# A change to a kernel

A Trainium2 kernel in raw Bass. Each change is traced through the code before it is run; then its result is given, and at the end why.

## The inputs

From the reference program:

~~~python
kernel_name = 'mk_gnn_preln_d1_gnn_r16_8da1f6'
~~~

The reference program's inputs, by name, type and shape:

~~~text
x: float32 [6250, 64]
src: int32 [206250]
dst: int32 [206250]
edge_attr_64: float32 [206250, 64]
L0_gnn_enc_node_w: float32 [64, 64]
L0_gnn_enc_node_b: float32 [64]
L0_gnn_enc_edge_w: float32 [64, 64]
L0_gnn_enc_edge_b: float32 [64]
L0_gnn_ln_g: float32 [4, 64]
L0_gnn_ln_b: float32 [4, 64]
L0_gnn_mlp1_w: float32 [4, 64, 128]
L0_gnn_mlp1_b: float32 [4, 128]
L0_gnn_mlp_ln_g: float32 [4, 128]
L0_gnn_mlp_ln_b: float32 [4, 128]
L0_gnn_mlp2_w: float32 [4, 128, 64]
L0_gnn_mlp2_b: float32 [4, 64]
L0_gnn_t: float32 [4]
~~~

## The kernel

This version passes the check below. Parts that the changes do not touch are left out, as marked.

~~~python
import concourse.bass as bass
from concourse import mybir
from contextlib import ExitStack
N_NODES = 6250
N_EDGES = 206250
C = 64
BANK = 512
C2 = 2 * C
LAYERS = 4
P = 128
STREAMS = 4
LANES = 32
N = 256
W = 2 * N
BLOCKS = N // LANES
CHUNKS = 202
PAIRS = CHUNKS // 2
N2 = 2 * N
W2 = 2 * W
QUADS = CHUNKS // 4
SLOT_PAIRS = (QUADS + 1, QUADS)
assert CHUNKS % 4 == 2
QUARTER = CHUNKS * N
EDGE_ROWS = STREAMS * QUARTER
COLS = EDGE_ROWS // P
assert COLS * P == EDGE_ROWS and EDGE_ROWS >= N_EDGES
RUN = N2 + 1
TRACK = 4 * RUN
EDGE_COLS = W2 + N2 // 2
LEAD = 3
TILES = -(-N_NODES // P)
GROUP = 7
GROUPS = TILES // GROUP
assert GROUPS * GROUP == TILES
WIDTHS = (4, 7, 7, 7, 7, 7, 6, 4)
NODE_GROUPS = len(WIDTHS)
FIRST = tuple(sum(WIDTHS[:i]) for i in range(NODE_GROUPS))
assert sum(WIDTHS) == TILES and max(WIDTHS) <= GROUP
FIND = 512
FIND_BLOCKS = EDGE_ROWS // FIND
SEEK = TILES + 2
assert FIND_BLOCKS * FIND == EDGE_ROWS
PIECES = 6
TARGETS = 3
EMPTY_ROW = EDGE_ROWS
MERGED_ROW = EDGE_ROWS + 1
STATE_ROWS = MERGED_ROW + TARGETS
HEADS = 2 * LANES
TRACK_PARTS = 4
TRACK_ROWS = HEADS // TRACK_PARTS
EPS_MSG = 1e-7
EPS_LN = 1e-5
BIG = 1e38
def build_program(nc, x, src, dst, dst_blocks, few, ids, attr, enc_w, edge_w, w1, w2, rows, columns, final_row, consts, out):
    f32, bf16, i32 = mybir.dt.float32, mybir.dt.bfloat16, mybir.dt.int32
    ALU = mybir.AluOpType
    ACT = mybir.ActivationFunctionType
    AXIS = mybir.AxisListType
    ds = bass.ds
    table = nc.dram_tensor("node_table", (TILES * P, C), f32, kind="Internal").ap()
    state = nc.dram_tensor("edge_state", (STATE_ROWS, C2), f32, kind="Internal").ap()
    resets = nc.dram_tensor("resets", (P, COLS), bf16, kind="Internal").ap()
    edge_rows = nc.dram_tensor("edge_rows", (PAIRS, P, EDGE_COLS), f32, kind="Internal").ap()
    tracks = nc.dram_tensor("tracks", (HEADS * PAIRS * TRACK, 1), f32, kind="Internal").ap()
# ... lines 65 to 69 left out
    with ctx:
        def sb(name, shape, dt=f32):
            return ctx.enter_context(nc.sbuf_tensor(name, shape, dt))
        def sem(name):
            return ctx.enter_context(nc.semaphore(name))
# ... lines 75 to 109 left out
        find_tmp = sb("find_tmp", [P, 10, SEEK])
        place = sb("place", [P, 4, SEEK], i32)
        end_i = sb("end_i", [P, TILES], i32)
        head_tmp = sb("head_tmp", [P, 5, 2])
# ... lines 114 to 122 left out
        made_resets = [made_s[u][:, W2:EDGE_COLS].bitcast(bf16) for u in range(2)]
        idx_all = sb("idx_all", [P, CHUNKS * BLOCKS], i32)
        idx_s = [sb(f"idx_s{u}", [P, 2 * BLOCKS], i32) for u in range(2)]
        reset_s = [edges[u][:, W2:EDGE_COLS].bitcast(bf16) for u in range(2)]
# ... lines 127 to 164 left out
        psum = ctx.enter_context(nc.psum_tensor("psum", [P, 8 * BANK], f32))
# ... lines 166 to 211 left out
        weighted = sem("weighted")
        accumulated = sem("accumulated")
        rows_ready = sem("rows_ready")
        rows_stored = [sem(f"rows_stored{s}") for s in range(2)]
# ... lines 216 to 265 left out
        def wait(eng, s, count):
            if not (isinstance(count, int) and count <= 0):
                eng.wait_ge(s, count)
        def hold(eng, passed, s, count):
            if not (isinstance(count, int) and count <= 0):
                eng.wait_ge(s, count)
                eng.sem_inc(passed, 1)
        def chunk_quads(eng, layer, body, tail=2):
            for i in range(4):
                body(layer * CHUNKS + i, i, 0, i, False)
            with eng.Fori(1, (CHUNKS - tail) // 4) as j:
                for i in range(4):
                    body(layer * CHUNKS + 4 * j + i, 4 * j + i, j, i, False)
            for k in range(CHUNKS - tail, CHUNKS):
                body(layer * CHUNKS + k, k, k // 4, k % 4, k == CHUNKS - 1)
        def pair_quads(eng, layer, body, tail):
            for u in range(2):
                body(layer * CHUNKS + 2 * u, u, 0, u)
            with eng.Fori(1, (PAIRS - tail) // 2) as j:
                for u in range(2):
                    body(layer * CHUNKS + 4 * j + 2 * u, 2 * j + u, j, u)
            for m in range(PAIRS - tail, PAIRS):
                body(layer * CHUNKS + 2 * m, m, m // 2, m % 2)
        def variances(pairs):
            return pairs[:, :].rearrange("p (t m) -> p t m", m=2)[:, :, 1]
        def means(pairs):
            return pairs[:, :].rearrange("p (t m) -> p t m", m=2)[:, :, 0]
        def halves(columns):
            return columns.rearrange("p (q w) -> p q w", q=2)
        def pairs_before(layer, j, u):
            return SLOT_PAIRS[u] * layer + j
        def table_stores(layer):
            return 16 * (GROUPS + NODE_GROUPS * layer)
        def all_layers(eng, body):
            body(0)
            with eng.Fori(1, LAYERS) as layer:
                body(layer)
        def tiles(i, width):
            return slice(FIRST[i] * width, (FIRST[i] + WIDTHS[i]) * width)
        @block.sync
        def _(sp):
            def load_params(layer):
                sp.dma_start(w1_s[:, :], w1[layer]).then_inc(params_in, 16)
                sp.dma_start(w2_s[:, :], w2[layer]).then_inc(params_in, 16)
                sp.dma_start(rows_s[:, :], rows[layer]).then_inc(params_in, 16)
            def load_attr(m, u):
                wait(sp, product_done, 2 * m - 2)
                sp.dma_start(attr_s[u][:, :], attr[m]).then_inc(attr_in[u], 16)
            def load_resets(m, u):
                sp.dma_start(made_resets[u],
                             resets_v[m].unsqueeze(1).to_broadcast([STREAMS, LANES, N2])).then_inc(reset_in[u], 16)
            def store_products(m, j, u):
                sp.wait_ge(product_copied, 2 * m + 2)
                sp.wait_ge(reset_in[u], 16 * (j + 1))
                sp.dma_start(edge_rows[m], made_s[u][:, :]).then_inc(product_out[u], 16)
            def load_edges(m, u):
                sp.dma_start(edges[u][:, :], edge_rows[m]).then_inc(edges_in[u], 16)
# ... lines 323 to 346 left out
            for u in range(2):
                sp.wait_ge(product_out[u], 16)
                load_edges(u, u)
                load_resets(2 + u, u)
            with sp.Fori(0, GROUPS) as g:
                sp.wait_ge(enc["z"], g + 1)
                sp.dma_start(table_v[:, ds(g * GROUP, GROUP), :],
# ... lines 354 to 356 left out
            def layer_body(layer):
                def store_rows(n, m, u):
                    sp.wait_ge(rows_ready, n + 2)
                    sp.dma_start(state_v[m], rows_out[u][:, :]).then_inc(rows_stored[u], 16)
                def pair(n, m, j, u):
                    known = isinstance(j, int)
                    after = u if known and m + 2 >= PAIRS else m + 2
                    if isinstance(layer, int):
                        if not known or m + 2 < PAIRS:
                            sp.wait_ge(product_out[u], 16 * (j + 2))
                        if not known or m + LEAD + 1 < PAIRS:
                            load_resets(m + LEAD + 1, u)
                        if not known or m + LEAD < PAIRS:
                            store_products(m + LEAD, j + 1 + u, 1 - u)
                        if not known or m + LEAD + 2 < PAIRS:
                            load_attr(m + LEAD + 2, 1 - u)
                    sp.wait_ge(scanned, n + 2)
                    load_edges(after, u)
                    sp.dma_start(tracks_v[m], track[u][LANES:LANES + HEADS, :]).then_inc(track_stored[u], 16)
                    if not (isinstance(m, int) and m == 0):
                        store_rows(n - 2, m - 1, 1 - u)
                    if isinstance(m, int) and m == PAIRS - 1:
# ... lines 379 to 386 left out
            layer_body(0)
            with sp.Fori(1, LAYERS) as layer:
                load_params(layer)
                layer_body(layer)
# ... lines 391 to 406 left out
        def _(pool):
# ... lines 408 to 413 left out
            def layer_body(layer):
                hold(pool, pool_passed, table_out, table_stores(layer))
                def chunk(n, k, j, i, last):
                    u, st = i // 2, i % 2
                    if st == 0:
                        hold(pool, pool_passed, idx_ready, PAIRS * layer + (2 if isinstance(k, int) and k == 0 else 2 * j + u + 1))
                    for b in range(BLOCKS):
                        at = W * st + C * b
                        col = BLOCKS * st + b
                        pool.indirect_dma_start(
                            gathered[u][:, at:at + C], None, table,
                            bass.IndirectOffsetOnAxis(ap=idx_s[u][:, col:col + 1], axis=0)).then_inc(rows_in[i], 16)
                chunk_quads(pool, layer, chunk)
                for u in range(2):
                    hold(pool, pool_passed, track_stored[u], 16 * SLOT_PAIRS[u] * (layer + 1))
# ... lines 429 to 451 left out
        def _(pe):
            def products(n, j, u, st):
                if st == 0:
                    pe.wait_ge(attr_in[u], 16 * (j + 1))
                wait(pe, product_copied, n)
                for q in range(2):
                    for half in range(2):
                        at, col = N2 * half + N * st, P * (2 * q + half)
                        last = pe.matmul(made_ps[:, N * q:N * q + N], edgew_s[:, col:col + P], attr_s[u][:, at:at + N],
                                         start=(half == 0), stop=(half == 1))
                last.then_inc(product_done, 1)
            pe.wait_ge(const_in, 80)
            for n in range(4):
                products(n, 0, n // 2, n % 2)
            with pe.Fori(0, GROUPS) as g:
                hold(pe, pe_passed, enc["pre"], g + 1)
                for i in range(GROUP):
# ... lines 469 to 471 left out
                for i in range(GROUP):
                    last = pe.matmul(conv_ps[:, C * i:C * i + C], preT[:, P * i:P * i + P], encw_s[:, :],
                                     start=True, stop=True)
                last.then_inc(enc["mm"], 1)
            for n in range(4, 6):
                products(n, 1, 0, n % 2)
            pe.wait_ge(counted, SEEK)
            for i in range(2):
                pe.matmul(small_ps[:, TILES * i:TILES * i + TILES], down, found[:, i, 0:TILES], start=True, stop=False,
                          skip_group_check=True)
                last = pe.matmul(small_ps[:, TILES * i + 1:TILES * i + TILES], wrap, found[:, i, 0:TILES - 1], start=False,
                                 stop=True, skip_group_check=True)
            last.then_inc(shifted, 1)
            pe.wait_ge(end_ready, 1)
            def layer_body(layer):
                pe.wait_ge(mix_ready, layer + 1)
                hold(pe, pe_passed, params_in, 48 * (layer + 1))
                pe.matmul(small_ps[0:C + 1, 0:C2], mix[:, :], w1_s[:, :], start=True, stop=True).then_inc(mixed, 1)
                if isinstance(layer, int):
                    products(6, 1, 1, 0)
                    products(7, 1, 1, 1)
                    with pe.Fori(2, QUADS) as j:
                        for i in range(4):
                            products(4 * j + i, j, i // 2, i % 2)
                    for n in range(4 * QUADS, CHUNKS):
                        products(n, QUADS, 0, n % 2)
                pe.wait_ge(weights_ready, layer + 1)
                hold(pe, pe_passed, tail_ready, layer + 1)
                for i in range(6):
                    pe.matmul(tails_ps[:, P * i:P * i + P], tails[:, i:i + 1].to_broadcast([P, TARGETS]), ident,
                              start=True, stop=True)
                hold(pe, pe_passed, head_done, layer + 1)
                for q in range(2):
                    last = pe.matmul(heads_ps[:, HEADS * q:HEADS * q + HEADS],
                                     head_m[:, q:q + 1].to_broadcast([HEADS, TARGETS]), ident[0:HEADS, 0:HEADS],
                                     start=True, stop=True)
                last.then_inc(tail_ps, 1)
                def turn_pre(i):
                    n = layer * NODE_GROUPS + i
                    pe.wait_ge(pre_ready, n + 1)
                    hold(pe, pe_passed, preT_copied, n)
                    for j in range(WIDTHS[i]):
                        last = pe.transpose(preT_ps[0:C, P * j:P * j + P], pre[i % 2][:, C * j:C * j + C], ident)
                    last.then_inc(preT_done, 1)
                def hidden(i):
                    n = layer * NODE_GROUPS + i
                    pe.wait_ge(preT_copied, n + 1)
                    wait(pe, norm_ready, n)
                    for j in range(WIDTHS[i]):
                        last = pe.matmul(hid_ps[:, C2 * j:C2 * j + C2], preT[:, P * j:P * j + P], w1c_s[:, :],
                                         start=True, stop=True)
                    last.then_inc(hid_done, 1)
                def turn_norm(i):
                    n = layer * NODE_GROUPS + i
                    pe.wait_ge(norm_ready, n + 1)
                    hold(pe, pe_passed, normT_ready, n)
                    for j in range(WIDTHS[i]):
                        last = pe.transpose(normT_ps[:, P * j:P * j + P], norm[:, C2 * j:C2 * j + C2], ident)
                    last.then_inc(normT_done, 1)
                def conv(i):
                    n = layer * NODE_GROUPS + i
                    pe.wait_ge(normT_ready, n + 1)
                    wait(pe, h_added, n)
                    for j in range(WIDTHS[i]):
                        last = pe.matmul(conv_ps[:, C * j:C * j + C], normT[:, P * j:P * j + P], w2c_s[:, :],
                                         start=True, stop=True)
                    last.then_inc(conv_done, 1)
                for i in range(NODE_GROUPS + 2):
                    if i >= 2:
                        conv(i - 2)
                    if i < NODE_GROUPS:
                        turn_pre(i)
                        hidden(i)
                    if 1 <= i <= NODE_GROUPS:
                        turn_norm(i - 1)
            all_layers(pe, layer_body)
        @block.scalar
        def _(act):
            def copy_products(u, st):
                act.activation(made_s[u][:, W * st:W * st + W], made_ps, ACT.Copy).then_inc(product_copied, 1)
            for n in range(4):
                act.wait_ge(product_done, n + 1)
                copy_products(n // 2, n % 2)
            act.wait_ge(made, 1)
            def encode_dev(g):
                act.wait_ge(enc["var"], g + 1)
                act.activation(dev[:, :], variances(moments), ACT.Sqrt, bias=eps_ln[:, :]).then_inc(enc["dev"], 1)
            def encode_norm(g):
                act.wait_ge(enc["shift"], g + 1)
                for i in range(GROUP):
                    last = act.activation(pre[0][:, C * i:C * i + C], x_s[:, ds(g * GROUP * C + i * C, C)], ACT.Relu,
                                          bias=shift[:, i:i + 1], scale=rstd[:, i:i + 1])
                last.then_inc(enc["pre"], 1)
            def encode_tail(g, last):
                if not last:
                    encode_dev(g + 1)
                act.wait_ge(enc["T"], g + 1)
                act.activation(preT[0:C, :], preT_ps[0:C, :], ACT.Copy).then_inc(enc["Tcopy"], 1)
                if not last:
                    encode_norm(g + 1)
                act.wait_ge(enc["mm"], g + 1)
                act.activation(tab[:, ds(g * GROUP * C, GROUP * C)], conv_ps, ACT.Copy).then_inc(enc["z"], 1)
            encode_dev(0)
            encode_norm(0)
            with act.Fori(0, GROUPS - 1) as g:
                encode_tail(g, False)
            encode_tail(GROUPS - 1, True)
            act.wait_ge(idx_in, 16)
            for u in range(2):
                act.activation(idx_s[u][:, :], idx_all[:, 2 * BLOCKS * u:2 * BLOCKS * u + 2 * BLOCKS], ACT.Copy).then_inc(idx_ready, 1)
            for n in range(4, 6):
                act.wait_ge(product_done, n + 1)
                act.wait_ge(product_out[0], 16)
                copy_products(0, n % 2)
            def layer_body(layer):
                def copy_idx(m, u):
                    act.activation(idx_s[u][:, :], idx_all[:, ds(m * 2 * BLOCKS, 2 * BLOCKS)], ACT.Copy).then_inc(idx_ready, 1)
                def messages(n, j, i):
                    s, u, st = i % 2, i // 2, i % 2
                    act.wait_ge(summed, n + 1)
                    if st == 0:
                        wait(act, track_stored[u], 16 * pairs_before(layer, j, u))
                    for q in range(2):
                        at = RUN * q + N * st
                        last = act.activation(message[u][:, at:at + N], turned[s][:, N * q:N * q + N], ACT.Relu,
                                              bias=bias_col[:, q:q + 1])
                    last.then_inc(message_done, 1)
                def logits(n, i):
                    s, u, st = i % 2, i // 2, i % 2
                    act.wait_ge(message_done, n + 1)
                    act.activation(halves(logit[s]), halves(message[u])[:, :, N * st:N * st + N], ACT.Copy,
                                   scale=t_col[:, :]).then_inc(logit_done, 1)
                def clip(n, i):
                    s = i % 2
                    act.wait_ge(diff_done, n + 1)
                    act.activation(decay[s][:, :], logit[s], ACT.Relu, scale=-1.0)
                    act.activation(weight[s], logit[s], ACT.Relu).then_inc(relu_done, 1)
                def exponents(n, i):
                    s = i % 2
                    act.wait_ge(relu_done, n + 1)
                    act.activation(decay[s][:, :], decay[s][:, :], ACT.Exp, scale=-1.0)
                    act.activation(weight[s], weight[s], ACT.Exp, scale=-1.0).then_inc(exps_done, 1)
                def chunk(n, k, j, i, last):
                    s, u = i % 2, i // 2
                    begun = not isinstance(k, int) or k >= 2
                    if begun:
                        clip(n - 2, i)
                    messages(n, j, i)
                    if begun:
                        exponents(n - 2, i)
                    logits(n, i)
                    if s == 1:
                        following = 2 * j + u + 2
                        copy_idx(u if isinstance(j, int) and following >= PAIRS else following, u)
                    if isinstance(layer, int) and (not isinstance(k, int) or k + 2 * LEAD < CHUNKS):
                        if s == 0:
                            act.wait_ge(product_out[1 - u], 16 * (j + 1 + u))
                        act.wait_ge(product_done, n + 2 * LEAD + 1)
                        copy_products(1 - u, s)
                    if last:
                        for n, i in ((n - 1, i - 1), (n, i)):
                            clip(n, i)
                            exponents(n, i)
                chunk_quads(act, layer, chunk, tail=6)
                act.wait_ge(merge_args, layer + 1)
                act.activation(merge_arg[:, :], merge_arg[:, :], ACT.Exp).then_inc(merge_exps, 1)
                def copy_pre(i):
                    n = layer * NODE_GROUPS + i
                    act.wait_ge(preT_done, n + 1)
                    wait(act, hid_done, n)
                    act.activation(preT[0:C, 0:WIDTHS[i] * P], preT_ps[0:C, 0:WIDTHS[i] * P], ACT.Copy).then_inc(preT_copied, 1)
                def spread_hidden(i):
                    n = layer * NODE_GROUPS + i
                    act.wait_ge(hid_done, n + 1)
                    for j in range(WIDTHS[i]):
                        last = act.activation(square_junk[:, C2 * j:C2 * j + C2], hid_ps[:, C2 * j:C2 * j + C2], ACT.Square,
                                              scale=C2 ** -0.5, accum_out=square_sum[:, j:j + 1])
                    last.then_inc(squared, 1)
                    act.wait_ge(squared, n + 1)
                    act.activation(dev1[:, 0:WIDTHS[i]], square_sum[:, 0:WIDTHS[i]], ACT.Sqrt,
                                   bias=eps_ln[:, :]).then_inc(dev1_ready, 1)
                def scale_hidden(i):
                    n = layer * NODE_GROUPS + i
                    act.wait_ge(rstd1_done, n + 1)
                    wait(act, normT_done, n)
                    for j in range(WIDTHS[i]):
                        last = act.activation(norm[:, C2 * j:C2 * j + C2], hid_ps[:, C2 * j:C2 * j + C2], ACT.Copy,
                                              scale=rstd1[:, j:j + 1])
                    last.then_inc(norm_ready, 1)
                def relu_norm(i):
                    n = layer * NODE_GROUPS + i
                    act.wait_ge(normT_done, n + 1)
                    wait(act, conv_done, n)
                    act.activation(normT[:, 0:WIDTHS[i] * P], normT_ps[:, 0:WIDTHS[i] * P], ACT.Relu,
                                   bias=w2_s[:, C + 1:C + 2], scale=w2_s[:, C:C + 1]).then_inc(normT_ready, 1)
                def spread_h(i):
                    n = layer * NODE_GROUPS + i
                    act.wait_ge(var2_ready, n + 1)
                    act.activation(dev2[:, 0:WIDTHS[i]], variances(moments2)[:, 0:WIDTHS[i]], ACT.Sqrt,
                                   bias=eps_ln[:, :]).then_inc(dev2_ready, 1)
                for i in range(NODE_GROUPS + 2):
                    if 1 <= i <= NODE_GROUPS:
                        spread_hidden(i - 1)
                        scale_hidden(i - 1)
                    if i >= 2:
                        spread_h(i - 2)
                    if i < NODE_GROUPS:
                        copy_pre(i)
                    if 1 <= i <= NODE_GROUPS:
                        relu_norm(i - 1)
            all_layers(act, layer_body)
        @block.vector
        def _(v):
            v.memset(eps_ln[:, :], EPS_LN)
            v.memset(preT[C:C + 1, :], 1.0)
            v.memset(empty[:, 0:C], 1.0)
            v.memset(empty[:, C:C2], -EPS_MSG)
            v.memset(h[:, :], 0.0)
            for u in range(2):
                v.memset(track[u][:, :], 0.0)
            v.memset(run[1][:, :], 0.0).then_inc(made, 1)
            v.wait_ge(seek_in, 32)
            v.tensor_copy(few_f[:, :], few_i[:, :])
            v.tensor_copy(ids_f[:, :], ids_i[:, :]).then_inc(seek_steps, 1)
            v.wait_ge(const_in, 80)
            v.tensor_copy(seek[:, 0:TILES], node_ids)
            v.wait_ge(seek_steps, 1)
            v.tensor_tensor(seek[:, TILES:SEEK], ids_f[:, 0:2], seek_off, ALU.add).then_inc(seek_steps, 1)
            v.tensor_scalar(piece_bias[:, :], piece_dst, ids_f[:, 2:3], None, ALU.is_equal).then_inc(seek_steps, 1)
            v.tensor_tensor(head_tmp[:, 0, :], piece_dst[:, 4:6], piece_dst[:, 1:3], ALU.not_equal).then_inc(seek_steps, 1)
            v.wait_ge(seek_steps, 4)
            v.tensor_tensor(piece_bias[:, 4:6], piece_bias[:, 4:6], head_tmp[:, 0, :], ALU.mult).then_inc(seek_steps, 1)
            v.wait_ge(seek_steps, 5)
            v.tensor_scalar(piece_bias[:, :], piece_bias[:, :], BIG, -BIG, ALU.mult, ALU.add).then_inc(seek_steps, 1)
            v.wait_ge(seek_steps, 6)
            v.tensor_copy(mix[:, :], ident[0:C + 1, 0:C + 1])
            def find_blocks(group):
                for t in group:
                    v.wait_ge(seek_steps, 6 + max(t - 1, 0))
                    v.tensor_scalar((norm, square_junk)[t % 2][:, 0:FIND_BLOCKS - 1], lasts, seek[:, t:t + 1], 0.0, ALU.is_le, ALU.add,
                                    accum_out=found[:, 0, t:t + 1]).then_inc(seek_steps, 1)
                v.wait_ge(seek_steps, 6 + group[-1] + 1)
                v.tensor_copy(block_i[:, group[0]:group[-1] + 1], found[:, 0, group[0]:group[-1] + 1]).then_inc(block_found, 1)
            def count_in_blocks(group):
                for t in group:
                    v.wait_ge(block_in[t % GROUP], 16 * (t // GROUP + 1))
                    wait(v, counted, t - 1)
                    v.tensor_scalar(run[0][:, FIND * (t % 2):FIND * (t % 2) + FIND], found_rows[t % GROUP], seek[:, t:t + 1], 0.0, ALU.is_le, ALU.add,
                                    accum_out=found[:, 1, t:t + 1]).then_inc(counted, 1)
            def group_of(g):
                return range(GROUP * g, min(GROUP * g + GROUP, SEEK))
            def mark_resets():
                apart = tab[:, 0:COLS]
                v.wait_ge(dst_in, 16)
                v.tensor_copy(arena[:, 0:COLS + 1], dst_i[:, :]).then_inc(set_up, 1)
                v.wait_ge(set_up, 1)
                v.tensor_tensor(apart, arena[:, 1:COLS + 1], arena[:, 0:COLS], ALU.not_equal).then_inc(set_up, 1)
                v.wait_ge(set_up, 2)
                v.tensor_scalar(resets_s[:, :], apart, -BIG, None, ALU.mult).then_inc(resets_made, 1)
                v.wait_ge(resets_made, 1)
# ... lines 732 to 758 left out
            def step(instruction):
                instruction.then_inc(end_steps, 1)
# ... lines 761 to 818 left out
            v.wait_ge(end_steps, 18)
            at_i, pair_i, lane_i, block_at = (place[:, i, 0:TILES] for i in range(4))
            v.tensor_copy(at_i, even_at).then_inc(end_steps, 1)
            v.wait_ge(end_steps, 19)
# ... lines 823 to 845 left out
            def layer_body(layer):
# ... lines 847 to 857 left out
                v.tensor_scalar(mean_junk[:, 0:C], w2_s[:, 0:C], -1.0 / C, 0.0, ALU.mult, ALU.add, accum_out=neg_means[:, 0:1])
                v.tensor_scalar(mean_junk[:, C:C2], b2_row, -1.0 / C, 0.0, ALU.mult, ALU.add,
                                accum_out=neg_means[:, 1:2]).then_inc(prepare_steps, 1)
                hold(v, dve_passed, prepare_steps, steps + 1)
                v.tensor_scalar(w2c_s[:, :], w2_s[:, 0:C], neg_means[:, 0:1], None, ALU.add)
                v.tensor_scalar(b2c_row[:, :], b2_row, neg_means[:, 1:2], None, ALU.add)
                hold(v, dve_passed, mixed, layer + 1)
                v.tensor_scalar(mean_junk[0:C + 1, :], small_ps[0:C + 1, 0:C2], -1.0 / C2, 0.0, ALU.mult, ALU.add,
                                accum_out=neg_means[0:C + 1, 2:3]).then_inc(prepare_steps, 1)
                hold(v, dve_passed, prepare_steps, steps + 2)
                v.tensor_scalar(w1c_s[:, :], small_ps[0:C + 1, 0:C2], neg_means[0:C + 1, 2:3], None, ALU.add).then_inc(weights_ready, 1)
                hold(v, dve_passed, weights_ready, layer + 1)
                def turn_edges(n, j, i):
                    s, u, st = i % 2, i // 2, i % 2
                    v.wait_ge(rows_in[i], 16 * BLOCKS * (pairs_before(layer, j, u) + 1))
                    v.transpose(turned[s].rearrange("p (q b e) -> p b q e", q=2, e=LANES),
                                gathered[u][:, W * st:W * st + W]).then_inc(turn_done, 1)
                def add_products(n, j, i):
                    s, u, st = i % 2, i // 2, i % 2
                    if st == 0:
                        v.wait_ge(edges_in[u], 16 * (pairs_before(layer, j, u) + 1))
                    v.wait_ge(turn_done, n + 1)
                    v.tensor_tensor(turned[s], turned[s], edges[u][:, W * st:W * st + W], ALU.add).then_inc(summed, 1)
                def run_maxima(n, j, i):
                    s, u, st = i % 2, i // 2, i % 2
                    v.wait_ge(logit_done, n + 1)
                    carried = maxima[u] if st == 1 or (i == 0 and isinstance(j, int) and j == 0) else maxima[1 - u]
                    carry_at = N if st == 1 else (0 if carried is maxima[u] else N2)
                    if carried is not maxima[u]:
                        v.tensor_copy(halves(maxima[u])[:, :, 0], halves(carried)[:, :, N2])
                    for q in range(2):
                        at = RUN * q + N * st + 1
                        last = v.tensor_tensor_scan(maxima[u][:, at:at + N], logit[s][:, N * q:N * q + N],
                                                    reset_s[u][:, N * st:N * st + N],
                                                    carried[:, RUN * q + carry_at:RUN * q + carry_at + 1], ALU.max, ALU.add)
                    last.then_inc(scanned, 1)
                def differences(n, i, last):
                    s = i % 2
                    u, st = i // 2, i % 2
                    before = halves(maxima[u])[:, :, N * st:N * st + N]
                    v.wait_ge(scanned, n + 1)
                    if last:
                        v.tensor_tensor(tails[:, 0:2], halves(logit[s])[:, :, N - 1], before[:, :, N - 1], ALU.max).then_inc(tail_steps, 1)
                        v.wait_ge(tail_steps, layer + 1)
                    v.tensor_tensor(halves(logit[s]), before, halves(logit[s]), ALU.subtract).then_inc(diff_done, 1)
                def weigh(n, i):
                    s, u, st = i % 2, i // 2, i % 2
                    v.wait_ge(exps_done, n + 1)
                    v.tensor_tensor(halves(wmsg), halves(message[u])[:, :, N * st:N * st + N], halves(weight[s]),
                                    ALU.mult).then_inc(weighted, 1)
                def run_sums(n, i, first):
                    s = i % 2
                    if first:
                        wait(v, accumulated, n)
                    for q in range(2):
                        v.tensor_tensor_scan(run[s][:, N * q:N * q + N], decay[s][:, N * q:N * q + N], weight[s][:, N * q:N * q + N],
                                             run[1 - s][:, N * q + N - 1:N * q + N], ALU.mult, ALU.add)
                    v.wait_ge(weighted, n + 1)
                    for q in range(2):
                        last = v.tensor_tensor_scan(run[s][:, W + N * q:W + N * q + N], decay[s][:, N * q:N * q + N],
                                                    wmsg[:, N * q:N * q + N], run[1 - s][:, W + N * q + N - 1:W + N * q + N],
                                                    ALU.mult, ALU.add)
                    last.then_inc(accumulated, 1)
                def turn_sums(n, j, i):
                    s, u, st = i % 2, i // 2, i % 2
                    v.wait_ge(accumulated, n + 1)
                    if st == 0:
                        wait(v, rows_stored[u], 16 * pairs_before(layer, j, u))
                    v.transpose(rows_out[u][:, 2 * W * st:2 * W * st + 2 * W].rearrange("p (b x c) -> p x b c", x=4, c=LANES),
                                run[s][:, :]).then_inc(rows_ready, 1)
                def chunk(n, k, j, i, last):
                    at = k if isinstance(k, int) else CHUNKS
                    back = lambda d: (j if i >= d else j - 1, (i - d) % 4)
                    if at >= 2:
                        run_maxima(n - 2, *back(2))
                    turn_edges(n, j, i)
                    if at >= 4:
                        turn_sums(n - 4, *back(4))
                    if at >= 2:
                        differences(n - 2, back(2)[1], False)
                    if at >= 3:
                        weigh(n - 3, back(3)[1])
                    add_products(n, j, i)
                    if at >= 3:
                        run_sums(n - 3, back(3)[1], at == 3)
                    if last:
                        run_maxima(n - 1, *back(1))
                        turn_sums(n - 3, *back(3))
                        differences(n - 1, back(1)[1], False)
                        weigh(n - 2, back(2)[1])
                        run_sums(n - 2, back(2)[1], False)
                        run_maxima(n, j, i)
                        turn_sums(n - 2, *back(2))
                        differences(n, i, True)
                        weigh(n - 1, back(1)[1])
                        run_sums(n - 1, back(1)[1], False)
                        turn_sums(n - 1, *back(1))
                        weigh(n, i)
                        run_sums(n, i, False)
                        turn_sums(n, j, i)
                chunk_quads(v, layer, chunk)
                sums_end = run[1][:, :].rearrange("p (x w) -> p x w", w=N)[:, :, N - 1]
                v.tensor_copy(tails[:, 2:6], sums_end).then_inc(tail_ready, 1)
                hv = h[:, :].rearrange("p (t c) -> p t c", c=C)
                v.tensor_tensor(hv, hv, b2c_row[:, :].unsqueeze(1).to_broadcast([P, TILES, C]), ALU.add).then_inc(b2_added, 1)
                hold(v, dve_passed, heads_in, 96 * (layer + 1))
                v.scalar_tensor_tensor(head_m[:, :], head_parts[:, 0:2], t_col[0:HEADS, :], head_parts[:, 2:4], ALU.mult,
                                       ALU.max).then_inc(head_done, 1)
                v.wait_ge(tail_ps, layer + 1)
                def by_piece(columns):
                    return columns.rearrange("p (q g c) -> p g q c", q=2, c=LANES)
                def split(columns):
                    return columns.rearrange("p (g q c) -> p g q c", q=2, c=LANES)
                full = 4 * C
                v.tensor_tensor(split(merge_arg[:, 0:full]), by_piece(tails_ps[:, 0:2 * P]),
                                piece_bias[0:TARGETS, 0:4].unsqueeze(2).unsqueeze(3).to_broadcast([TARGETS, 4, 2, LANES]), ALU.add)
                v.tensor_tensor(split(merge_arg[:, full:6 * C]), by_piece(heads_ps),
                                piece_bias[0:TARGETS, 4:6].unsqueeze(2).unsqueeze(3).to_broadcast([TARGETS, 2, 2, LANES]),
                                ALU.add).then_inc(merge_steps, 1)
                v.wait_ge(merge_steps, 3 * layer + 1)
                pieces = merge_arg[:, :].rearrange("p (k c) -> p k c", c=C)
                v.tensor_reduce(merge_max[:, :], merge_arg[:, :].rearrange("p (k c) -> p c k", c=C), AXIS.X, ALU.max).then_inc(merge_steps, 1)
                v.wait_ge(merge_steps, 3 * layer + 2)
                v.tensor_tensor(pieces, pieces, merge_max[:, :].unsqueeze(1).to_broadcast([TARGETS, PIECES, C]),
                                ALU.subtract).then_inc(merge_args, 1)
                v.wait_ge(merge_exps, layer + 1)
                for i in range(2):
                    v.tensor_tensor(split(merge_sum[:, PIECES * C * i:PIECES * C * i + full]),
                                    by_piece(tails_ps[:, 2 * P * (i + 1):2 * P * (i + 2)]), split(merge_arg[:, 0:full]), ALU.mult)
                last = v.tensor_tensor(merge_sum[:, :].rearrange("p (x k c) -> p x k c", x=2, c=C)[:, :, 4:6, :],
                                       head_rows[:, :].rearrange("p (k x c) -> p x k c", x=2, c=C),
                                       pieces[:, 4:6, :].unsqueeze(1).to_broadcast([TARGETS, 2, 2, C]), ALU.mult)
                last.then_inc(merge_steps, 1)
                v.wait_ge(merge_steps, 3 * layer + 3)
                v.tensor_reduce(merged[:, :].rearrange("p (x c) -> p x c", x=2),
                                merge_sum[:, :].rearrange("p (x k c) -> p x c k", x=2, c=C), AXIS.X, ALU.add).then_inc(merged_ready, 1)
                v.tensor_copy(gamma_ps, gamma_row).then_inc(gamma_ready, 1)
                hold(v, dve_passed, gamma_ready, layer + 1)
                hold(v, dve_passed, b2_added, layer + 1)
                def aggregate(i):
                    n, w = layer * NODE_GROUPS + i, WIDTHS[i]
                    hold(v, dve_passed, ends_part[i], 16 * w * (layer + 1))
                    rows = ends[:, FIRST[i]:FIRST[i] + w, :]
                    q = quot_ps[:, 0:w * C].rearrange("p (t c) -> p t c", c=C)
                    v.reciprocal(q, rows[:, :, 0:C]).then_inc(quot_steps, 1)
                    v.wait_ge(quot_steps, 2 * n + 1)
                    v.tensor_tensor(q, rows[:, :, C:C2], q, ALU.mult).then_inc(quot_steps, 1)
                    v.wait_ge(quot_steps, 2 * n + 2)
                    wait(v, preT_done, n - 1)
                    v.tensor_tensor(pre[i % 2][:, 0:w * C], quot_ps[:, 0:w * C], tab[:, tiles(i, C)], ALU.add).then_inc(pre_ready, 1)
                def invert_hidden(i):
                    n, w = layer * NODE_GROUPS + i, WIDTHS[i]
                    hold(v, dve_passed, dev1_ready, n + 1)
                    v.reciprocal(rstd1[:, 0:w], dev1[:, 0:w]).then_inc(rstd1_done, 1)
                def add_conv(i):
                    n, w = layer * NODE_GROUPS + i, WIDTHS[i]
                    v.wait_ge(conv_done, n + 1)
                    v.tensor_tensor(h[:, tiles(i, C)], conv_ps[:, 0:w * C], h[:, tiles(i, C)], ALU.add).then_inc(h_added, 1)
                    hold(v, dve_passed, h_added, n + 1)
                    for j in range(w):
                        at = C * (FIRST[i] + j)
                        last = v.bn_stats(stats2[:, 6 * j:6 * j + 6], h[:, at:at + C])
                    last.then_inc(stats2_done, 1)
                    hold(v, dve_passed, stats2_done, n + 1)
                    for j in range(w):
                        last = v.bn_aggr(moments2[:, 2 * j:2 * j + 2], stats2[:, 6 * j:6 * j + 6])
                    last.then_inc(var2_ready, 1)
                def next_table(i):
                    n, w = layer * NODE_GROUPS + i, WIDTHS[i]
                    v.wait_ge(dev2_ready, n + 1)
                    v.reciprocal(rstd2[:, 0:w], dev2[:, 0:w]).then_inc(rstd2_done, 1)
                    hold(v, dve_passed, rstd2_done, n + 1)
                    for j in range(w):
                        at = C * (FIRST[i] + j)
                        last = v.scalar_tensor_tensor(quot_ps[:, C * j:C * j + C], h[:, at:at + C], rstd2[:, j:j + 1],
                                                      gamma_ps, ALU.mult, ALU.mult)
                    last.then_inc(scaled, 1)
                    hold(v, dve_passed, scaled, n + 1)
                    v.tensor_tensor(tab[:, tiles(i, C)].rearrange("p (t c) -> p t c", c=C),
                                    quot_ps[:, 0:w * C].rearrange("p (t c) -> p t c", c=C),
                                    neg_beta[:, :].unsqueeze(1).to_broadcast([P, w, C]), ALU.max).then_inc(tab_ready, 1)
                for i in range(NODE_GROUPS + 2):
                    if 1 <= i <= NODE_GROUPS:
                        invert_hidden(i - 1)
                    if i >= 2:
                        add_conv(i - 2)
# ... lines 1044 to 1050 left out
def kernel(**inputs):
    import numpy as np
    import concourse.bacc as bacc
    from concourse import mybir as _mybir
    from concourse.bass_utils import run_bass_kernel_spmd
    def arr(name):
        return np.asarray(inputs[name])
    pad_nodes, pad_edges = TILES * P - N_NODES, EDGE_ROWS - N_EDGES
    x = np.concatenate([arr("x"), np.zeros((pad_nodes, C), np.float32)])
# ... lines 1060 to 1097 left out
    on_lanes = lambda a: np.tile(a.reshape(LAYERS, 2, LANES), (1, 1, STREAMS))
# ... lines 1099 to 1101 left out
    data = {
        "x": x.reshape(TILES, P, C).transpose(1, 0, 2).reshape(P, TILES * C),
        "src": src.reshape(STREAMS, CHUNKS, BLOCKS, LANES).transpose(0, 3, 1, 2).reshape(P, CHUNKS * BLOCKS),
        "dst": windows[:, ::COLS].reshape(P, COLS + 1),
        "dst_blocks": dst_blocks,
# ... lines 1107 to 1118 left out
    data = {f"in_{k}": np.ascontiguousarray(a) for k, a in data.items()}
    nc = bacc.Bacc("TRN2", target_bir_lowering=False, num_devices=1)
    args = [nc.dram_tensor(k, a.shape, _mybir.dt.from_np(a.dtype), kind="ExternalInput").ap() for k, a in data.items()]
    out = nc.dram_tensor("out_nodes", (P, TILES * C), _mybir.dt.float32, kind="ExternalOutput").ap()
    build_program(nc, *args, out)
    result = run_bass_kernel_spmd(nc, [data], core_ids=[0]).results[0]["out_nodes"]
    return result.reshape(P, TILES, C).transpose(1, 0, 2).reshape(TILES * P, C)[:N_NODES]
~~~

## The check

Each version is built for the chip and then run in the instruction-level simulator with its race detector on. The run must end, and the outputs must be finite and agree with the reference within bounds. A version can fail by a data race, a semaphore race, a deadlock, NaN or inf, wrong values, a read of memory that it has not written, or a refusal by the build. The simulator fills memory that was never written with NaN and refuses most reads of bytes that still belong to an earlier tile.

## Change 1, to the kernel above

~~~diff
--- before.py
+++ after.py
@@ -614,6 +614,16 @@
                 def chunk(n, k, j, i, last):
                     s, u = i % 2, i // 2
                     begun = not isinstance(k, int) or k >= 2
+                    if last:
+                        clip(n - 2, i)
+                        exponents(n - 2, i)
+                        clip(n - 1, i - 1)
+                        exponents(n - 1, i - 1)
+                        messages(n, j, i)
+                        logits(n, i)
+                        clip(n, i)
+                        exponents(n, i)
+                        return
                     if begun:
                         clip(n - 2, i)
                     messages(n, j, i)
@@ -628,10 +638,6 @@
                             act.wait_ge(product_out[1 - u], 16 * (j + 1 + u))
                         act.wait_ge(product_done, n + 2 * LEAD + 1)
                         copy_products(1 - u, s)
-                    if last:
-                        for n, i in ((n - 1, i - 1), (n, i)):
-                            clip(n, i)
-                            exponents(n, i)
                 chunk_quads(act, layer, chunk, tail=6)
                 act.wait_ge(merge_args, layer + 1)
                 act.activation(merge_arg[:, :], merge_arg[:, :], ACT.Exp).then_inc(merge_exps, 1)
@@ -940,22 +946,74 @@
                     add_products(n, j, i)
                     if at >= 3:
                         run_sums(n - 3, back(3)[1], at == 3)
-                    if last:
-                        run_maxima(n - 1, *back(1))
-                        turn_sums(n - 3, *back(3))
-                        differences(n - 1, back(1)[1], False)
-                        weigh(n - 2, back(2)[1])
-                        run_sums(n - 2, back(2)[1], False)
-                        run_maxima(n, j, i)
-                        turn_sums(n - 2, *back(2))
-                        differences(n, i, True)
-                        weigh(n - 1, back(1)[1])
-                        run_sums(n - 1, back(1)[1], False)
-                        turn_sums(n - 1, *back(1))
-                        weigh(n, i)
-                        run_sums(n, i, False)
-                        turn_sums(n, j, i)
-                chunk_quads(v, layer, chunk)
+                def catch_up():
+                    def place(k):
+                        return layer * CHUNKS + k, k // 4, k % 4
+                    def turn(k):
+                        turn_edges(*place(k))
+                    def add(k):
+                        add_products(*place(k))
+                    def peak(k):
+                        run_maxima(*place(k))
+                    def differ(k):
+                        differences(layer * CHUNKS + k, k % 4, k == CHUNKS - 1)
+                    def sums(k):
+                        n = layer * CHUNKS + k
+                        v.wait_ge(accumulated, n)
+                        weigh(n, k % 4)
+                        run_sums(n, k % 4, False)
+                    def leave(k):
+                        turn_sums(*place(k))
+                    z = CHUNKS - 5
+                    peak(z - 2)
+                    turn(z)
+                    leave(z - 4)
+                    differ(z - 2)
+                    sums(z - 3)
+                    add(z)
+                    sums(z - 2)
+                    peak(z - 1)
+                    turn(z + 1)
+                    leave(z - 3)
+                    differ(z - 1)
+                    add(z + 1)
+                    peak(z)
+                    differ(z)
+                    sums(z - 1)
+                    turn(z + 2)
+                    leave(z - 2)
+                    leave(z - 1)
+                    add(z + 2)
+                    peak(z + 1)
+                    differ(z + 1)
+                    sums(z)
+                    turn(z + 3)
+                    leave(z)
+                    add(z + 3)
+                    peak(z + 2)
+                    differ(z + 2)
+                    sums(z + 1)
+                    leave(z + 1)
+                    peak(z + 3)
+                    differ(z + 3)
+                    sums(z + 2)
+                    leave(z + 2)
+                    turn(z + 4)
+                    add(z + 4)
+                    sums(z + 3)
+                    peak(z + 4)
+                    leave(z + 3)
+                    differ(z + 4)
+                    sums(z + 4)
+                    leave(z + 4)
+                for i in range(4):
+                    chunk(layer * CHUNKS + i, i, 0, i, False)
+                with v.Fori(1, (CHUNKS - 6) // 4) as j:
+                    for i in range(4):
+                        chunk(layer * CHUNKS + 4 * j + i, 4 * j + i, j, i, False)
+                k = CHUNKS - 6
+                chunk(layer * CHUNKS + k, k, k // 4, k % 4, False)
+                catch_up()
                 sums_end = run[1][:, :].rearrange("p (x w) -> p x w", w=N)[:, :, N - 1]
                 v.tensor_copy(tails[:, 2:6], sums_end).then_inc(tail_ready, 1)
                 hv = h[:, :].rearrange("p (t c) -> p t c", c=C)
~~~

### Trace

1. The diff, in order.
 - Scalar `chunk`: a new `if last:` block runs clip and exponents for n-2, the same for n-1, then messages, logits, clip and exponents for n, and then `return`. It touches logit, decay, weight, message, turned, `diff_done`, `relu_done`, `exps_done`. The return leaves the rest of the body unexecuted.
 - Scalar: the old `if last:` tail is removed.
 - Vector: the old tail is replaced by `catch_up`, covering chunks 197 to 201, with `sums` gaining `v.wait_ge(accumulated, n)`.
 - Vector: `chunk_quads` is replaced by chunks 0-3, `Fori(1, 49)` (4 to 195), and chunk 196.

2. Vector coverage. z = 197. Chunk 196 ends with peak 194, turn/add 196, leave 192, differ 194, sums 193. `catch_up` then does peak 195..201, turn and add 197..201, leave 193..201, differ 195..201, sums 194..201, each once and ascending. So `scanned`, `accumulated`, `rows_ready` and the others still rise by 202 per layer.

3. Do the reordered vector reads keep their buffers?
 - run[s]: sums(k) overwrites what leave(k-2) reads. leave 193 precedes sums 195, leave 194 precedes sums 196, leave 195 sums 197, leave 196 sums 198, leave 197 sums 199, leave 198 sums 200, leave 199 sums 201.
 - The carry from run[1-s] and the single `wmsg` need sums(k-1) complete. The Trainium skill's VectorE page says the DRAIN does not make a same-engine read-after-write safe; here `wait_ge(accumulated, n)` closes it.
 - Carry in maxima: between peak(k) and peak(k+1) there is always differ(k), which waits `scanned` n+1.

4. Cross-engine reuse.
 - decay/weight: clip(k) waits `diff_done`, so differ(k) must follow sums(k-2). Differ 197 follows sums 195, 198 follows 196, 199 follows 197, 200 follows 198, 201 follows 200. Closed.
 - turned: turn(k) must follow peak(k-2), whose `logit_done` wait implies messages(k-2) has read. Turn 197 follows peak 195, 198 follows 196, 199 follows 197, 200 follows 198, 201 follows 200. Closed.
 - message[u]: messages(k) needs add(k), which must follow sums(k-4). Add 197 follows sums 194, 198 follows 195, 199 follows 196, 200 follows 197, 201 follows 199. Closed.
 - logit[s]: scalar does clip(k-2) before logits(k). At k = 201 clip 199 comes first. Closed.
 - The buffer declarations, including PSUM placement, are in the left-out part; each named buffer above keeps its handoff.

5. Can layer 0 stall in the new tail? Scalar order is clip 195, m197, e195, l197; clip 196, m198, e196, l198; clip 197, m199, e197, l199; clip 198, m200, e198, l200; then clip/e 199, clip/e 200, m201, l201, clip/e 201.
 - sums 194 needs e194, behind m196: add 196 is done. sums 195 needs e195, behind m197: add 197 precedes it. sums 196 needs m198: add 198 precedes. sums 197 needs m199: add 199 precedes. sums 198 needs m200: add 200 precedes.
 - peak 200 needs l200, issued in chunk 200. sums 199 needs clip 199: differ 199 is done. sums 200 needs clip 200: differ 200 is done. peak 201 needs m201: add 201 precedes. sums 201 needs differ 201. No cycle.

6. Sync engine against the tail.
 - add 200 waits `edges_in[0]` at 16*51. That load is at pair 98, after `scanned` 198 (peak 197); reaching pair 98 needs `rows_ready` 194 (leave 193). Both precede.
 - leave 196 needs pair 96 stored: pair 97's body, peak 195 and leave 193, precede. leave 198 needs pair 97 stored: leave 195 and peak 197 precede. leave 200 needs pair 98 stored: peak 199 and leave 197 precede.
 - messages 200 needs `track_stored[0]` 16*50, following `scanned` 198. Available. Layer 0's edge chunks complete.

7. What does the scalar `return` skip? Below it stand
 `if s == 1: following = 2 * j + u + 2; copy_idx(u if ... following >= PAIRS else following, u)`
 and the product block. For k = 201: k + 6 < 202 is false, so the product block was idle anyway. But i = 1, so s = 1, u = 0, j = 50, following = 102 >= 101: the old code ran `copy_idx(0, 0)` here. It restored pair 0's indices into idx_s[0] for the next layer and incremented `idx_ready`. The new block contains no `copy_idx`.

8. Count of `idx_ready`. The prologue adds 2. Before the change, odd k from 1 to 201 gave 101 per layer: total 103 after layer 0. Now odd k from 1 to 199 gives 100: total 102. Within layer 0, Pool's largest wait is pair 100 (j = 50, u = 0): 2*50+0+1 = 101, met by k = 197's copy. Chunk 199 copies pair 1 for the next layer, reaching 102.

9. Layer 1, k = 0 on Pool: `hold(pool, pool_passed, idx_ready, PAIRS * layer + 2)` = 101 + 2 = 103. The value is 102. Could a later increment rescue it? The next is scalar `copy_idx` in layer 1's chunk 1, after messages(202), which waits `summed` >= 203. That needs add(202), which needs turn_edges(202), waiting `rows_in[0]` for gathers of layer 1. Pool issues those only after the 103 wait. The cycle is Pool → scalar → vector → Pool.

10. Could an unprinted line increment `idx_ready`? Parts of kernel and layer_body are left out, but the printed increments gave exactly 103 against the wait of 103, so the passing count leaves no spare. Scalar's merge exponent does not increment it either.

11. Weighing. The vector reorder, the riskiest-looking part, closes on `accumulated`, the differ/sums order and the peak/turn order. The certain fault is the lost `copy_idx(0, 0)` at chunk 201. No race is shown before it: Pool stops before reading stale idx_s[0]. The forecast is that layer 0 finishes and layer 1 hangs at Pool's first index wait, on every schedule.

Verdict before the run: it deadlocks (chance of passing: 3 in 100).

### Result

The version deadlocked.

~~~text
DeadlockException: Deadlock detected!
simulate(): machine quiescent with 6 timeline(s) still parked — deadlock:
  Core 0: DVE waits for PL, PL waits for ACT, ACT waits for DVE.
  The program has branches, so an instruction said to be still to come may never run.
  Core 0: DVE is stuck at I-4842 (StreamTranspose, kernel.py:879): rows_in0 (Sem112) is 6528 and must be >= 6656. PL I-1303 (DMACopy, kernel.py:423) would add 16, but comes 2 instructions after I-1300, where PL is stuck; 23 more instructions would add to it.
  Core 0: PL is stuck at I-1300 (EventSemaphore, just before kernel.py:423): idx_ready (Sem109) is 102 and must be >= 103. ACT I-3076 (Activation, kernel.py:588) would add 1, but comes 8 instructions after I-5770, where ACT is stuck; 5 more instructions would add to it.
  Core 0: ACT is stuck at I-5770 (FusedRegOps, just before kernel.py:596): summed (Sem132) is 202 and must be >= 203. DVE I-4851 (TensorTensor, kernel.py:886) would add 1, but comes 3 instructions after I-4842, where DVE is stuck; 13 more instructions would add to it.
  Core 0: SP is stuck at I-341 (DMACopy, kernel.py:322): scanned (Sem135) is 202 and must be >= 204. DVE I-4860 (TensorScalarPtr, kernel.py:896) would add 1, but comes 8 instructions after I-4842, where DVE is stuck; 13 more instructions would add to it.
  Core 0: PE is stuck at I-2187 (EventSemaphore, just before kernel.py:501): tail_ready (Sem162) is 1 and must be >= 2. DVE I-5249 (TensorCopy, kernel.py:1018) would add 1, but comes 214 instructions after I-4842, where DVE is stuck.
~~~

## Trying a fix

Steps 7 to 9 found this fault. PL's `idx_ready` at 102 against 103 is step 9's wait; DVE's `rows_in0` at 6528 and ACT's `summed` at 202 are its cycle. The repair must restore `copy_idx(0, 0)` after `messages(n, j, i)` at chunk 201.

~~~diff
--- before.py
+++ after.py
@@ -622,4 +622,5 @@
                         messages(n, j, i)
                         logits(n, i)
+                        copy_idx(u, u)
                         clip(n, i)
                         exponents(n, i)
~~~

At chunk 201, `u` is 0, so the restored call refills `idx_s[0]` with pair 0 and lifts `idx_ready` to 103. It follows the `summed` wait in `messages`, so the gathers of pair 100 have finished with the old indices. The product block was idle there and needs no repair. The remaining risk is a fault in the reordered vector tail that shows only from layer 1, but its counts and handoffs repeat per layer, so a pass is likely. Chance of passing: 88 in 100.

The patched version passed the check.

The pass confirms that the restored call breaks the ring of waits and that the reordered vector tail holds in this check over all layers; the patched version was not run on a chip. It cures the fault: `copy_idx(u, u)` restores both the indices and the increment at their old place after `logits`. No part of the change is given up. A call after the last `exponents(n, i)` would also supply both, but later in scalar order.

## Why change 1 failed

A wait for at least a count can pass only if enough increments are reachable without it. The code's counts decide the case. Before the change every odd chunk of a layer, the last included, ran `copy_idx`, so each layer added `PAIRS` increments, as Pool's `PAIRS * layer` assumes. The Trainium skill's page on debugging hangs names unsatisfiable semaphore waits as a cause of hangs, so a chip would hang too (not run).

The trace in hindsight. Steps 7 to 9 decided it, and they hold. Step 10 ruled out an unprinted increment of `idx_ready` although parts of the kernel are left out, and its reason does not hold: a pass shows that the count reached at least 103, not that there was none to spare. Its conclusion is right all the same, since the reported value of 102 is the one that the printed increments give. Steps 5 and 6 held that layer 0's edge chunks complete in the reordered tail; `summed` and `scanned` at 202 and `tail_ready` at 1 bear this out. The buffer reuse in steps 3 and 4 is supported by the pass of the patched version, since its patch leaves the vector tail alone; that says nothing about a chip.

To carry over. When an early `return` is added for the last trip of a loop body, list every statement below it that still ran on that trip and that the new block does not repeat. Recount each semaphore raised there against every later wait on it, those of the next outer iteration included, and check who reads the data written there.
